# A change to a kernel

A Trainium2 kernel in raw Bass. Each change is traced through the code before it is run; then its result is given, and at the end why.

## The inputs

From the reference program:

~~~python
kernel_name = 'mk_conv_seq_d2_conv_nchw192_r2_618e9b'
~~~

The reference program's inputs, by name, type and shape:

~~~text
x: float32 [4, 96, 32, 32]
L0_conv_gamma: float32 [96]
L0_conv_beta: float32 [96]
L0_conv_W_in: float32 [96, 384]
L0_conv_conv_w: float32 [192, 4]
L0_conv_conv_b: float32 [192]
L0_conv_W_xproj: float32 [192, 38]
L0_conv_W_dt: float32 [6, 192]
L0_conv_b_dt: float32 [192]
L0_conv_A_log: float32 [192, 16]
L0_conv_D: float32 [192]
L0_conv_W_out: float32 [192, 96]
L1_conv_bn_gamma: float32 [96]
L1_conv_bn_beta: float32 [96]
L1_conv_qkv_w: float32 [288, 96]
L1_conv_qkv_b: float32 [288]
L1_conv_dm_w: float32 [49, 32, 7, 7]
L1_conv_dm_b: float32 [49]
L1_conv_rel_bias: float32 [49, 6]
L1_conv_proj_w: float32 [96, 96]
L1_conv_proj_b: float32 [96]
L1_conv_c1_w: float32 [384, 96]
L1_conv_c1_b: float32 [384]
L1_conv_c2_w: float32 [96, 384]
L1_conv_c2_b: float32 [96]
~~~

## The kernel

This version passes the check below. Parts that the changes do not touch are left out, as marked.

~~~python
from contextlib import ExitStack
import concourse.bass as bass
from concourse import mybir
import numpy as np
F32 = mybir.dt.float32
BF16 = mybir.dt.bfloat16
ALU = mybir.AluOpType
ACT = mybir.ActivationFunctionType
AX = mybir.AxisListType
B, C, H, W = 4, 96, 32, 32
L = H * W
HALF = L // 2
E_IN, N_ST, RANK, TAPS = 192, 16, 6, 4
PAD = TAPS - 1
E_LO, E_HI = 128, E_IN - 128
PAIR_ROWS = E_HI
LN_EPS = 1e-5
A_RING, H_RING, HC_RING, C_RING, SUM_LAG = 4, 4, 4, 4, 3
ROWS = 3 * 2 * N_ST + RANK
LOADS = [4, 7, 12, 8]
HEADS, HD, WIN = 6, 16, 7
K2 = WIN * WIN
R = WIN // 2
HP = H + 2 * R
# ... lines 25 to 37 stand in the diff
def scan_order(ap, direction):
    return ap if direction == 0 else ap[:, ::-1]
def cols(th, n=HALF):
    return slice(th * n, (th + 1) * n)
TILE_ORDER = [("L", 0, 0), ("L", 1, 0), ("H", 0, 0), ("L", 0, 1), ("L", 1, 1), ("H", 0, 1),
              ("L", 2, 0), ("H", 1, 0), ("L", 3, 0), ("L", 2, 1), ("H", 1, 1), ("L", 3, 1)]
# ... lines 44 to 94 left out
def mamba(nc, t, x1, early, bn_stats, bc_d):
    with ExitStack() as ctx:
        def sb(name, shape, dt=F32):
            return ctx.enter_context(nc.sbuf_tensor(name, shape, dt))
        def ps(name, shape):
            return ctx.enter_context(nc.psum_tensor(name, shape, F32))
        def sem(name):
            return ctx.enter_context(nc.semaphore(name))
# ... lines 103 to 140 left out
        job_done = sem("job_done")
        left_act = sem("left_act")
        left_dve = sem("left_dve")
# ... lines 144 to 175 left out
        def bank(*job):
            return f_ps[:, J(*job) % 2, :]
        def left(eng, n):
            same = [j for j in JOBS[:n] if (j[0] == "out") == (JOBS[n - 1][0] == "out")]
            eng.wait_ge(left_dve if JOBS[n - 1][0] == "out" else left_act, len(same))
# ... lines 181 to 185 left out
        def _(sp):
# ... lines 187 to 205 left out
            for group, done in zip(groups, loaded):
                for dst, src in group:
                    sp.dma_start(dst, src).then_inc(done, 16)
            for dst, src in early.loads:
                sp.dma_start(dst, src).then_inc(early.loaded, 16)
# ... lines 211 to 221 left out
            def load_b(k):
                i = POOL_UNITS.index(k)
                for b, d in tile_seqs(k // N_ST):
                    sp.wait_ge(c_stored[seq_slot(b, d)], 16 * (b // 2 + 1))
                if i >= B_RING:
                    sp.wait_ge(b_copied, i - B_RING + 1)
                replicate(b_rep, i % B_RING, k, 0, b_in[i % B_RING])
            for k in range(UNITS):
                tile, n = divmod(k, N_ST)
                if n == 0:
                    for b, d in tile_seqs(tile):
                        sp.wait_ge(c_stored[seq_slot(b, d)], 16 * (b // 2 + 1))
                if k >= C_RING:
                    sp.wait_ge(hc_done, k - C_RING + 1)
# ... lines 236 to 243 left out
        def _(pe):
            def free(n):
                if n > 2:
                    left(pe, n - 2)
            def norm_job(name, b, th):
                n = J(name, b, th)
                free(n)
                if name == "cen":
                    pe.matmul(bank(name, b, th)[0:C, :], center[:, 0, :], x1[:, b, cols(th)], start=True,
                              stop=True).then_inc(job_done, 1)
                else:
                    pe.wait_ge(squared, 2 * b + th + 1)
                    pe.matmul(bank(name, b, th)[0:C, :], center[:, 1, :], var[:, cols(th)], start=True,
                              stop=True).then_inc(job_done, 1)
            def conv_job(tile, th, j):
# ... lines 259 to 264 left out
                if kind == "L":
                    mm = pe.matmul(out, w_taps[:, j, 0:E_LO], xn[:, i, s:s + HALF], start=(j == 0),
                                   stop=(j == TAPS - 1))
                else:
                    for part in range(2):
                        mm = pe.matmul(out[E_HI * part:E_HI * part + E_HI, :], w_taps[:, j, E_LO:E_IN],
                                       xn[:, 2 * i + part, s:s + HALF], start=(j == 0), stop=(j == TAPS - 1))
                if j == TAPS - 1:
                    mm.then_inc(job_done, 1)
            def xp_job(b, d, th, part):
# ... lines 275 to 280 left out
                else:
                    pe.wait_ge(xr_ready, CONVS.index(high) + 1)
                    rows = tile_rows(high, b)
                    pe.matmul(out, w_x[rows, 1, :], xr_of(high)[rows, cols(th)], start=False,
                              stop=True).then_inc(job_done, 1)
            def dt_job(tile, th):
# ... lines 287 to 289 left out
                for b, d in tile_seqs(tile):
                    left(pe, J("xp", b, d, 1))
                    w = w_dt[rank, 0:E_LO] if kind_of(tile) == 0 else w_dt[rank, E_LO:E_IN]
                    mm = pe.matmul(bank("dt", tile, th)[tile_rows(tile, b), :], w,
                                   dbc[rank, seq_slot(b, d), cols(th)], start=True, stop=True)
                mm.then_inc(job_done, 1)
            def z_job(g, th):
# ... lines 297 to 299 left out
                for b, _ in tile_seqs(tile):
                    w = w_z[:, 0:E_LO] if kind_of(tile) == 0 else w_z[:, E_LO:E_IN]
                    mm = pe.matmul(bank("z", g, th)[tile_rows(tile, b), :], w,
                                   xn[:, b, PAD + th * HALF:PAD + th * HALF + HALF], start=True, stop=True)
                mm.then_inc(job_done, 1)
            def out_job(b, th, part):
# ... lines 306 to 308 left out
                rows = tile_rows(tile, b)
# ... lines 310 to 315 left out
                mm = pe.matmul(out[0:C, :], w_out[rows, kind_of(tile), :], y[rows, g % 3, cols(th)],
                               start=(part == 0), stop=(part == 1))
                if part == 1:
                    mm.then_inc(job_done, 1)
# ... lines 320 to 335 left out
            def spread_b(k):
# ... lines 337 to 344 left out
                for th in range(2):
                    for b, d in tile_seqs(tile):
                        rows = tile_rows(tile, b)
                        mm = pe.matmul(bu[rows, k % 2, cols(th)],
                                       pick[:, n:n + 1].to_broadcast([ROWS - RANK, rows.stop - rows.start]),
                                       st[:, seq_slot(b, d), cols(th)], start=True, stop=True)
                mm.then_inc(spread, 1)
            def sum_states(k):
# ... lines 353 to 374 left out
                for th in range(2):
                    mm = pe.matmul(y_ps[:, cols(th)], ident[:, :], hc[:, k % HC_RING, cols(th)],
# ... lines 377 to 418 left out
        def _(act):
# ... lines 420 to 432 left out
            def variance_left(b, th):
                leave(("var", b, th), var[:, cols(th)], bank("var", b, th)[0:C, :], ACT.Ln, bias=norm[:, 2:3])
                if th == 1:
                    left(act, J("var", b, 1))
                    nc.scalar.activation(var[:, :], var[:, :], ACT.Exp, scale=-0.5).then_inc(inverse, 1)
            def affine(b):
                act.wait_ge(scaled, b + 1)
                nc.scalar.activation(xi(b, cols(0, L)), xi(b, cols(0, L)), ACT.Identity, scale=norm[:, 0:1],
                                     bias=norm[:, 1:2]).then_inc(normalised, 1)
            def conv_left(tile, th):
                if th == 0 and tile in XR_BEFORE:
                    act.wait_ge(summed, N_ST * XR_BEFORE[tile] + SKIP_UNIT + 2)
                leave(("conv", tile, th), xr_of(tile)[:, cols(th)], bank("conv", tile, th),
                      bias=conv_b[:, kind_of(tile):kind_of(tile) + 1])
# ... lines 447 to 449 left out
            def xp_left(b, d, th):
                slot = seq_slot(b, d)
                if b >= 2 and th == 0:
                    act.wait_ge(c_stored[slot], 16)
                    act.wait_ge(st_done, SEQS.index((b - 2, d)) + 1)
                    act.wait_ge(job_done, J("dt", tile_of("H", 0, d), 1))
                leave(("xp", b, d, th), dbc[:, slot, cols(th)], bank("xp", b, d, th)[0:ROWS, :], ACT.Copy)
                if th == 1:
                    left(act, J("xp", b, d, 1))
                    act.dma_start(bc_d[2 * b + d], dbc[0:2 * N_ST, slot, :]).then_inc(c_stored[slot], 16)
                    if b >= 2:
                        act.wait_ge(spread, products_before(N_ST * (tile_of("H", 0, d) + 1)))
# ... lines 462 to 469 left out
            def dt_left(tile, th):
# ... lines 471 to 476 left out
                act.wait_ge(job_done, J("dt", tile, th))
                nc.scalar.activation(dt[:, tile % 2, cols(th)], bank("dt", tile, th), ACT.Relu,
                                     bias=b_dt[:, kind:kind + 1])
                nc.scalar.activation(t3[:, cols(th)], bank("dt", tile, th), ACT.Abs, bias=b_dt[:, kind:kind + 1])\
                    .then_inc(left_act, 1)
            def softplus(tile):
                left(act, J("dt", tile, 1))
                nc.scalar.activation(t3[:, :], t3[:, :], ACT.Exp, scale=-1.0).then_inc(soft_act, 1)
                act.wait_ge(soft_act, 4 * tile + 1)
                nc.scalar.activation(t4[:, :], t3[:, :], ACT.Ln, bias=1.0).then_inc(soft_act, 1)
                if tile >= 2:
                    act.wait_ge(bu_done, products_before(N_ST * (tile - 1)))
                nc.scalar.activation(u[:, tile % 2, :], t3[:, :], ACT.Identity, bias=1.0).then_inc(soft_act, 1)
# ... lines 490 to 522 left out
            def decay(k):
# ... lines 524 to 530 left out
                nc.scalar.activation(a[:, k % A_RING, :], dt[:, tile % 2, :], ACT.Exp,
                                     scale=a_neg[:, kind_of(tile), n:n + 1]).then_inc(exp_done, 1)
# ... lines 533 to 539 left out
            def copy_y(k):
                tile, n = divmod(k - SUM_LAG, N_ST)
                if n == 0 and 0 < tile <= N_TILES and TILE_ORDER[tile - 1][2] == 0:
                    g = 3 * ((tile - 1) // 6) + (tile - 1) % 3
                    act.wait_ge(summed, N_ST * tile)
                    if g >= 3:
                        for b, _ in tile_seqs(group_tiles(g - 3)[0]):
                            act.wait_ge(job_done, J("out", b, 1))
# ... lines 548 to 588 left out
        def scale_norm(engine, eng, b):
            eng.wait_ge(inverse, b + 1)
            engine.tensor_tensor(xn[:, b, PAD:PAD + L], xn[:, b, PAD:PAD + L], var[:, :], ALU.mult)\
                .then_inc(scaled, 1)
        def rest(engine, eng, i):
            b, d = SEQS[i]
            slot = seq_slot(b, d)
            eng.wait_ge(st_high, i + 1)
            eng.wait_ge(c_stored[slot], 16 * (b // 2 + 1))
            engine.tensor_tensor(dbc[0:96, slot, :], dbc[0:96, slot, :], st[:, slot, :], ALU.subtract)\
                .then_inc(st_rest, 1)
        def lowest(engine, eng, i):
            slot = seq_slot(*SEQS[i])
            eng.wait_ge(st_mid, 2 * i + 2)
            engine.tensor_tensor(st[0:32, slot, :], dbc[0:32, slot, :], mid[0:32, :], ALU.subtract)\
                .then_inc(st_done, 1)
        def soft_lost(engine, eng, tile):
            eng.wait_ge(soft_act, 4 * tile + 4)
            engine.tensor_tensor(t4[:, :], t4[:, :], u[:, tile % 2, :], ALU.subtract).then_inc(soft, 1)
        def soft_more(engine, eng, tile):
            eng.wait_ge(soft, 4 * tile + 1)
            engine.tensor_tensor(t4[:, :], t4[:, :], t3[:, :], ALU.add).then_inc(soft, 1)
        def soft_sum(engine, eng, tile):
            eng.wait_ge(soft, 4 * tile + 2)
            engine.tensor_tensor(dt[:, tile % 2, :], dt[:, tile % 2, :], t4[:, :], ALU.add).then_inc(soft, 1)
        def dt_times_x(engine, eng, tile):
            eng.wait_ge(soft, 4 * tile + 3)
            eng.wait_ge(xr_ready, CONVS.index(tile) + 1)
            engine.tensor_tensor(u[:, tile % 2, :], dt[:, tile % 2, :], xr_of(tile), ALU.mult).then_inc(soft, 1)
        @block.gpsimd
        def _(pool):
# ... lines 620 to 638 left out
            def read_out(k):
# ... lines 640 to 643 left out
                nc.gpsimd.tensor_tensor(hc[:, k % HC_RING, :], h[:, k % H_RING, :], c_rep[:, k % C_RING, :],
                                        ALU.mult).then_inc(hc_done, 1)
            def b_product(k):
# ... lines 647 to 651 left out
                nc.gpsimd.tensor_tensor(b_rep[:, i % B_RING, :], b_rep[:, i % B_RING, :], u[:, tile % 2, :],
                                        ALU.mult).then_inc(b_times_u, 1)
# ... lines 654 to 659 left out
        def _(dve):
            def add_out(b, th):
                dve.wait_ge(job_done, J("out", b, th))
                nc.vector.scalar_tensor_tensor(out=x1[:, b, cols(th)], in0=bank("out", b, th)[0:C, :], scalar=0.5,
                                               in1=x1[:, b, cols(th)], op0=ALU.mult, op1=ALU.add)\
                    .then_inc(left_dve, 1)
            def gate(g):
                dve.wait_ge(summed, N_ST * (group_tiles(g)[1] + 1))
                dve.wait_ge(z_ready, g + 1)
                nc.vector.tensor_tensor(y[:, g % 3, :], y_ps[:, :], z[:, :], ALU.mult).then_inc(gated, 1)
# ... lines 670 to 676 left out
            def scan(k):
# ... lines 678 to 685 left out
                nc.vector.tensor_tensor_scan(
                    scan_order(h[:, k % H_RING, :], d), scan_order(a[:, k % A_RING, :], d),
                    scan_order(bu[:, k % 2, :], d), 0.0, ALU.mult, ALU.add).then_inc(scanned, 1)
# ... lines 689 to 711 left out
            nc.vector.tensor_scalar(a_neg[:, :, :], a_neg[:, :, :], -1.0, None, ALU.mult).then_inc(set_up, 1)
# ... lines 713 to 730 left out
            nc.vector.tensor_tensor(hc[:, (UNITS - 1) % HC_RING, :], h[:, (UNITS - 1) % H_RING, :],
                                    c_rep[:, (UNITS - 1) % C_RING, :], ALU.mult).then_inc(hc_last, 1)
# ... lines 733 to 747 left out
            left(dve, len(JOBS))
def attention(nc, t, x1, early, bn_stats, scratch):
    scores_d, v_d, o_d = scratch
    with ExitStack() as ctx:
        def sb(name, shape, dt=F32):
            return ctx.enter_context(nc.sbuf_tensor(name, shape, dt))
        def ps(name, shape):
            return ctx.enter_context(nc.psum_tensor(name, shape, F32))
        def sem(name):
            return ctx.enter_context(nc.semaphore(name))
        qkv_w, qkv_b, qkv_scale, bn = early.qkv_w, early.qkv_b, early.qkv_scale, early.bn
        qkv_s = sb("qkv_s", [C, 3 * C])
        qkv_bias = sb("qkv_bias", [128, 3])
        bn_eps = sb("bn_eps", [C, 1])
        warm = sb("warm", [C, 1])
# ... lines 763 to 778 stand in the diff
        vw = sb("vw", [128, 2, HD, WIN, HP])
        prod_v = sb("prod_v", [128, WIN, HD, W])
        prod_p = sb("prod_p", [128, WIN, HD, W])
        acc_p = sb("acc_p", [128, HD, W])
        o_t = sb("o_t", [128, HD, W])
        o = sb("o", [C, L])
        up = sb("up", [128, 3, L])
        sc_ps = ps("sc_ps", [128, 2, HALF])
        e_ps = ps("e_ps", [128, 2 * HALF])
        acc_ps = ps("acc_ps", [128, 2 * HALF])
        mx = e_ps[:, 2 * HALF - W:]
        acc_v = acc_ps.rearrange("p (k c x) -> p k c x", k=2, x=W)
        g_ps = ps("g_ps", [128, G_BANKS, HALF])
        loaded = [sem(f"l1_loaded{i}") for i in range(2)]
        padded = sem("padded")
        zeroed = sem("zeroed")
        bn_step = sem("bn_step")
        rel_ready = sem("rel_ready")
# ... lines 797 to 803 stand in the diff
        v_stored = [sem(f"v_stored{b}") for b in range(B)]
        at_in = [sem(f"at_in{i}") for i in range(2)]
        vw_in = [sem(f"vw_in{i}") for i in range(2)]
        soft = sem("soft")
        less = sem("less")
# ... lines 809 to 817 left out
        def pv_before(j):
            return sum(5 * n + 2 for n in DVE_ROWS[:j])
        def row_start(j, r):
            return pv_before(j) + 5 * r
        def e_rows(lo, hi):
# ... lines 823 to 862 stand in the diff
            second = [(proj_w[:, :], t["proj_w"]), (proj_b[:, :], t["proj_b"]), (c1_w[:, :], t["c1_w"]),
                       (c1_b[:, :], t["c1_b"]), (c2_w[:, :, :], t["c2_w"]), (c2_b[:, :], t["c2_b"])]
            assert (len(first), len(second)) == L1_LOADS
            def load_weights(group, done):
# ... lines 867 to 876 stand in the diff
                             v[32:128, b % 2].rearrange("p y x -> p (y x)")).then_inc(v_stored[b], 16)
            def load_scores(p, th):
                j, rows = p // 2, slice(HALF * th, HALF * th + HALF)
                if j >= 2 and p % 2 == 0 and th == 0:
                    sp.wait_ge(pv, pv_before(j - 1))
                    sp.wait_ge(pp, pp_before(j - 1))
                sp.wait_ge(sc_stored[p % 2][th], 32 * (p // 2 + 1))
                for i in range(2):
                    y = 64 * (p % 2) + 32 * i + 16 * th
                    sp.dma_start(at[y:y + 16, j % 2, :, :],
                                 scores_d[2 * p + i, :, rows].rearrange("k (y x) -> y k x", x=W))\
                        .then_inc(at_in[j % 2], 16)
            def load_values(j):
                if j >= 2:
                    sp.wait_ge(pv, pv_before(j - 1))
                    sp.wait_ge(pp, pp_before(j - 1))
                for b in range(4 * j // HEADS, (4 * j + 3) // HEADS + 1):
                    sp.wait_ge(v_stored[b], 16)
                for i in range(4):
                    src = v_d[4 * j + i, 0]
                    win = bass.AP(src.tensor, src.offset, [[HP, H], [HP * HP, HD], [1, WIN * HP]])
                    sp.dma_start(vw[32 * i:32 * i + 32, j % 2].rearrange("p c r x -> p c (r x)"), win)\
                        .then_inc(vw_in[j % 2], 16)
            def store_o(j):
                sp.wait_ge(normed, j + 1)
                for i in range(4):
                    sp.dma_start(o_d[4 * j + i].rearrange("c (y x) -> y c x", x=W), o_t[32 * i:32 * i + 32, :, :])\
                        .then_inc(o_stored, 16)
            def load_o(b):
                sp.wait_ge(o_stored, 64 * ((HEADS * b + HEADS - 1) // 4 + 1))
                if b:
                    sp.wait_ge(job_done, JOB["mlp", b - 1, 1])
# ... lines 909 to 918 stand in the diff
                for th in range(2):
# ... lines 920 to 926 stand in the diff
                if p % 2 and j < TILES:
                    load_values(j)
                    if j >= 2:
                        store_o(j - 2)
                        if j - 2 == LAST_TILE[0]:
# ... lines 932 to 936 left out
            for b in range(B):
                for th in range(2):
                    left(sp, ("mlp", b, 8 + th))
                    sp.dma_start(t["out"][b][:, cols(th)], x1[:, b, cols(th)]).then_inc(out_s, 16)
            sp.wait_ge(out_s, 32 * B)
            sp.wait_ge(o_stored, 16 * IMAGES)
        @block.tensor
        def _(pe):
            def free(job):
                if job > G_BANKS:
                    left(pe, list(JOB)[job - G_BANKS - 1])
# ... lines 948 to 963 stand in the diff
                w = slice(0, 128) if i < 2 else slice(160, 288)
                pe.matmul(bank(n), qkv_s[:, w], x1[:, b, cols(i % 2)], start=True, stop=True).then_inc(job_done, 1)
            def four(th):
                n = JOB["four", th]
                free(n)
                for b in range(B):
                    mm = pe.matmul(bank(n)[32 * b:32 * b + 32, :], qkv_s[:, 128:160], x1[:, b, cols(th)], start=True,
# ... lines 971 to 990 stand in the diff
                free(n)
                if i < 2:
                    if i == 0:
                        pe.wait_ge(o_in, 16 * (b + 1))
                    pe.matmul(bank(n)[0:C, :], proj_w[:, :], o[:, cols(i)], start=True, stop=True)\
                        .then_inc(job_done, 1)
                elif i < 8:
                    m, th = (i - 2) % 3, (i - 2) // 3
                    left(pe, ("mlp", b, th))
                    pe.matmul(bank(n)[:, :], c1_w[:, 128 * m:128 * m + 128], x1[:, b, cols(th)], start=True,
                              stop=True).then_inc(job_done, 1)
                else:
                    th = i - 8
                    left(pe, ("mlp", b, 4 + 3 * th))
                    for m in range(3):
                        mm = pe.matmul(bank(n)[0:C, :], c2_w[:, m, :], up[:, m, cols(th)], start=(m == 0),
                                       stop=(m == 2))
                    mm.then_inc(job_done, 1)
# ... lines 1009 to 1027 stand in the diff
            pe.wait_ge(loaded[1], 16 * L1_LOADS[1])
            for b in range(B):
                for i in range(10):
                    mlp(b, i)
        @block.scalar
        def _(act):
# ... lines 1034 to 1078 stand in the diff
                nc.scalar.activation(at[:, j % 2, n:K2, :], at[:, j % 2, n:K2, :], ACT.Exp).then_inc(exped, 1)
                act.wait_ge(less, 2 * j + 2)
                if j:
                    act.wait_ge(pv, row_start(j - 1, DVE_ROWS[j - 1] - 1) + 1)
                nc.scalar.activation(e_rows(0, DVE_ROWS[j]), at[:, j % 2, 0:n, :], ACT.Exp).then_inc(e_copied, 1)
            def mlp(b):
                for i in range(2, 8):
                    n = JOB["mlp", b, i]
                    m, th = (i - 2) % 3, (i - 2) // 3
                    act.wait_ge(job_done, n)
                    nc.scalar.activation(up[:, m, cols(th)], g_ps[:, n % G_BANKS, :], ACT.Gelu,
                                         bias=c1_b[:, m:m + 1]).then_inc(left_act, 1)
# ... lines 1091 to 1115 stand in the diff
                mlp(b)
        def product(engine, j, dy, lo, hi, e, prod):
            win = vw[:, j % 2, :, dy, :]
            shifted = bass.AP(win.tensor, win.offset + lo, [list(win.ap[0]), [1, hi - lo], [WIN * HP, HD], [1, W]])
            return engine.tensor_tensor(prod, shifted, e[:, lo:hi].unsqueeze(2).broadcast_to([128, hi - lo, HD, W]),
                                        ALU.mult)
        def fold_p(pool, j, base, first):
            for n, (lo, hi) in enumerate((((0, 3), (4, 7)), ((0, 2), (2, 4)))):
                pool.wait_ge(pp, base + n)
                nc.gpsimd.tensor_tensor(prod_p[:, lo[0]:lo[1]], prod_p[:, lo[0]:lo[1]], prod_p[:, hi[0]:hi[1]],
                                        ALU.add).then_inc(pp, 1)
            pool.wait_ge(pp, base + 2)
            if first:
                if j:
                    pool.wait_ge(normed, j)
                nc.gpsimd.tensor_tensor(acc_p[:, :, :], prod_p[:, 0], prod_p[:, 1], ALU.add).then_inc(pp, 1)
                return
            nc.gpsimd.tensor_tensor(prod_p[:, 0], prod_p[:, 0], prod_p[:, 1], ALU.add).then_inc(pp, 1)
            pool.wait_ge(pp, base + 3)
            nc.gpsimd.tensor_tensor(acc_p[:, :, :], acc_p[:, :, :], prod_p[:, 0], ALU.add).then_inc(pp, 1)
# ... lines 1136 to 1149 stand in the diff
                for n, dy in enumerate(range(DVE_ROWS[j], WIN)):
                    base = pp_before(j) + max(5 * n - 1, 0)
                    if base:
                        pool.wait_ge(pp, base)
                    product(nc.gpsimd, j, dy, 0, WIN, at[:, j % 2, WIN * dy:WIN * dy + WIN, :],
                            prod_p[:, :, :, :]).then_inc(pp, 1)
                    fold_p(pool, j, base + 1, n == 0)
        @block.vector
        def _(dve):
            for n in range(2 * B - 2, 2 * B):
                nc.vector.bn_stats(bn_stats[:, n, :], x1[:, n // 2, cols(n % 2)]).then_inc(bn_step, 1)
            nc.vector.memset(bn_eps[:, :], BN_EPS)
            dve.wait_ge(bn_step, 2)
            nc.vector.bn_aggr(bn_mv[:, :], bn_stats[:, :, :]).then_inc(bn_step, 1)
            dve.wait_ge(bn_step, BN_VAR + 1)
            nc.vector.reciprocal(bn_scale[:, :], bn_scale[:, :]).then_inc(bn_step, 1)
            dve.wait_ge(early.loaded, 16 * len(early.loads))
# ... lines 1167 to 1184 stand in the diff
                n = JOB["mlp", b, i]
                bias = proj_b if i < 2 else c2_b
                dve.wait_ge(job_done, n)
                if i >= 8:
                    left(dve, ("mlp", b, i - 8))
                nc.vector.scalar_tensor_tensor(out=x1[:, b, cols(i % 2)], in0=g_ps[0:C, n % G_BANKS, :],
                                               scalar=bias[:, 0:1], in1=x1[:, b, cols(i % 2)],
                                               op0=ALU.add, op1=ALU.add).then_inc(left_dve, 1)
            def maximum(j):
# ... lines 1194 to 1199 left out
                n = WIN * DVE_ROWS[j]
                for rows in (slice(n, K2), slice(0, n)):
# ... lines 1202 to 1204 left out
            def row(j, dy):
# ... lines 1206 to 1209 left out
                if dy == 0:
                    if j:
                        dve.wait_ge(normed, j)
                    product(nc.vector, j, dy, 0, 2, e, acc_v).then_inc(pv, 1)
                    product(nc.vector, j, dy, 2, WIN, e, prod_v[:, 2:]).then_inc(pv, 1)
                    n = 2
                else:
                    product(nc.vector, j, dy, 0, WIN, e, prod_v[:, :, :, :]).then_inc(pv, 1)
# ... lines 1218 to 1221 left out
                for k in range(2 * n - 2, WIN - 1, 2):
                    dve.wait_ge(pv, base + n)
                    nc.vector.tensor_tensor(acc_v, acc_v, prod_v[:, k:k + 2], ALU.add).then_inc(pv, 1)
                    n += 1
                dve.wait_ge(pv, base + n)
                nc.vector.tensor_tensor(acc_v[:, 0], acc_v[:, 0], prod_v[:, WIN - 1], ALU.add).then_inc(pv, 1)
            def tile(j):
# ... lines 1229 to 1231 left out
                for dy in range(DVE_ROWS[j]):
                    row(j, dy)
                    if dy == 0:
                        n = WIN * DVE_ROWS[j]
                        nc.vector.tensor_reduce(den[:, 0, :], at[:, j % 2, n:K2].rearrange("p k x -> p x k"), AX.X,
                                                ALU.add).then_inc(soft, 1)
                        nc.vector.tensor_reduce(den[:, 1, :], e_rows(0, DVE_ROWS[j]).rearrange("p k x -> p x k"), AX.X,
                                                ALU.add).then_inc(soft, 1)
                        dve.wait_ge(soft, 5 * j + 3)
                        nc.vector.tensor_tensor(den[:, 0, :], den[:, 0, :], den[:, 1, :], ALU.add).then_inc(soft, 1)
# ... lines 1242 to 1248 left out
                nc.vector.tensor_tensor(acc_p[:, :, :], acc_p[:, :, :], acc_v[:, 1], ALU.add).then_inc(pv, 1)
                dve.wait_ge(pv, base + 1)
                nc.vector.tensor_tensor(acc_v[:, 0], acc_v[:, 0], acc_p[:, :, :], ALU.add).then_inc(pv, 1)
# ... lines 1252 to 1255 left out
                nc.vector.tensor_tensor(o_t[:, :, :], acc_v[:, 0],
                                        den[:, 1, :].unsqueeze(1).broadcast_to([128, HD, W]),
                                        ALU.mult).then_inc(normed, 1)
# ... lines 1259 to 1265 left out
        def sb(name, shape):
            return ctx.enter_context(nc.sbuf_tensor(name, shape, F32))
        self.qkv_w, self.qkv_b, self.qkv_scale = sb("qkv_w", [C, 3 * C]), sb("qkv_b", [128, 3]), sb("qkv_scale", [128, 3])
# ... lines 1269 to 1275 left out
def program(nc, t):
    scratch = (nc.dram_tensor("scores_d", (IMAGES, K2, L), F32, kind="Internal").ap(),
               nc.dram_tensor("v_d", (IMAGES, HD, HP * HP), F32, kind="Internal").ap(),
               nc.dram_tensor("o_d", (IMAGES, HD, L), F32, kind="Internal").ap())
    with ExitStack() as ctx:
        x1 = ctx.enter_context(nc.sbuf_tensor("x1", [C, B, L], F32))
# ... lines 1282 to 1285 left out
def constants():
    center = np.stack([np.eye(C) - 1.0 / C, np.full((C, C), 1.0 / C)], 1)
    q_scale = np.ones((128, 3))
    q_scale[:, 0:2] = np.tile(np.repeat([HD ** -0.5, 1.0], HD), 4)[:, None]
    q_scale[0:HD, 2] = HD ** -0.5
    return {"center": center, "ident": np.eye(128), "pick": np.tile(np.eye(2 * N_ST, N_ST), (3, 1)),
            "qkv_scale": q_scale}
def kernel(**inputs):
# ... lines 1294 to 1296 left out
    def col(v):
        return v.reshape(-1, 1)
    order = [s * C + hd * HD + c for hd in range(HEADS) for s in range(2) for c in range(HD)] + \
        list(range(2 * C, 3 * C))
    xp_order = 3 * list(range(RANK, RANK + 2 * N_ST)) + list(range(RANK))
    arrays = {
        "x": g["x"].reshape(B, C, L), "gamma": col(g["gamma"]), "beta": col(g["beta"]), "W_in": g["W_in"],
        "conv_w": g["conv_w"].T.reshape(1, TAPS * E_IN), "conv_b": col(g["conv_b"]), "W_xproj": g["W_xproj"][:, xp_order],
        "W_dt": g["W_dt"], "b_dt": col(g["b_dt"]), "D": col(g["D"]), "W_out": g["W_out"],
# ... lines 1306 to 1312 stand in the diff
    }
    arrays.update({k: v.astype(np.float32) for k, v in constants().items()})
    nc = _bacc.Bacc("TRN2", target_bir_lowering=False, num_devices=1)
    t, feed = {}, {}
    for name, v in arrays.items():
        v = np.ascontiguousarray(v)
        feed[f"in_{name}"] = v
        t[name] = nc.dram_tensor(f"in_{name}", v.shape, F32, kind="ExternalInput").ap()
# ... lines 1321 to 1323 left out
    return r.results[0]["out_x"].reshape(B, C, H, W)
~~~

## The check

Each version is built for the chip and then run in the instruction-level simulator with its race detector on. The run must end, and the outputs must be finite and agree with the reference within bounds. A version can fail by a data race, a semaphore race, a deadlock, NaN or inf, wrong values, a read of memory that it has not written, or a refusal by the build. The simulator fills memory that was never written with NaN and refuses most reads of bytes that still belong to an earlier tile.

## Change 1, to the kernel above

~~~diff
--- before.py
+++ after.py
@@ -25,13 +25,16 @@
 IMAGES = B * HEADS
 PAIRS = IMAGES // 2
 TILES = IMAGES // 4
-X4_ROWS = H + 3
+QW = W + R
+QN = R + H * QW + 1
+XH_ROWS = H - 1
 DX_ORDER = (R, 0, 1, 2, 4, 5, 6)
-X4_RING = 6
+XV_RING, XH_RING = 4, 6
 G_BANKS = 2
+FIRST_UP = 6
 BN_EPS = 1e-5
-BN_VAR, BN_DONE = 3, 9
-L1_LOADS = (6, 6)
+BN_VAR, BN_FIRST, BN_DONE = 3, 7, 10
+L1_LOADS = (7, 6)
 DVE_ROWS = (4, 4, 4, 4, 4, 4)
 DVE_MLP = {(4, 3): ((0, 0),), (5, 0): ((0, 8),), (5, 1): ((1, 0),), (5, 2): ((1, 8),), (5, 3): ((2, 0),)}
 LAST_TILE = [(HEADS * b + HEADS - 1) // 4 for b in range(B)]
@@ -763,16 +766,17 @@
         bn_mv = sb("bn_mv", [C, nc.vector.BN_AGGR_DIM])
         bn_scale, bn_shift = sb("bn_scale", [C, 1]), sb("bn_shift", [C, 1])
         w_up = sb("w_up", [128, WIN, 64])
-        w_low = sb("w_low", [96, WIN, 64])
+        w_side = sb("w_side", [128, R, 2, 64])
         rel = sb("rel", [128, HEADS // 2])
         dm_b = sb("dm_b", [128, 1])
         proj_w, proj_b = sb("proj_w", [C, C]), sb("proj_b", [C, 1])
         c1_w, c1_b = sb("c1_w", [C, 4 * C]), sb("c1_b", [128, 3])
         c2_w, c2_b = sb("c2_w", [128, 3, C]), sb("c2_b", [C, 1])
-        qk = sb("qk", [128, 2, 2, HP, W])
-        qk4 = sb("qk4", [128, HP, W])
+        qk = sb("qk", [128, 2, 2, QN])
+        qk4 = sb("qk4", [128, QN])
         v = sb("v", [128, 2, HP, HP])
-        x4 = sb("x4", [128, X4_RING, X4_ROWS, W])
+        xv = sb("xv", [128, XV_RING, H, W])
+        xh = sb("xh", [128, XH_RING, XH_ROWS, QW])
         sc = sb("sc", [128, 2, L])
         at = sb("at", [128, 2, K2, W])
         den = sb("den", [128, 2, W])
@@ -797,7 +801,11 @@
         job_done = sem("g_done")
         left_act = sem("left_act")
         left_dve = sem("left_dve")
-        x4_in = [sem(f"x4_in{i}") for i in range(X4_RING // 2)]
+        bias_done = sem("bias_done")
+        bias_left = sem("bias_left")
+        xh_in = [sem(f"xh_in{i}") for i in range(XH_RING // 2)]
+        xv_first = sem("xv_first")
+        xv_done = sem("xv_done")
         scored = sem("scored")
         sc_out = sem("sc_out")
         sc_stored = [[sem(f"sc_stored{i}_{th}") for th in range(2)] for i in range(2)]
@@ -823,40 +831,46 @@
             return e_ps[:, WIN * W * lo:WIN * W * hi].rearrange("p (k x) -> p k x", x=W)
         def pp_before(j):
             return sum(5 * (WIN - n) - 1 for n in DVE_ROWS[:j])
-        def put_image(eng, image):
+        def grid(flat):
+            return flat[:, R:R + H * QW].rearrange("p (y x) -> p y x", x=QW)[:, :, 0:W]
+        def bias_of(m):
+            column = HALF + m if m else 0
+            return acc_ps[:, column:column + 1]
+        def image_of(image):
             b, hd = divmod(image, HEADS)
+            if hd < 4:
+                return ("qkv", b, 1), qk[32 * hd:32 * hd + 32, 0, b % 2, :]
+            if hd == 4:
+                return ("four", 1), qk4[32 * b:32 * b + 32, :]
+            return ("qkv", b, 3), qk[0:32, 1, b % 2, :]
+        def put_side(eng, image):
             p = image // 2
-            if hd < 4:
-                left(eng, ("qkv", b, 1))
-                src = qk[32 * hd:32 * hd + 32, 0, b % 2]
-            elif hd == 4:
-                left(eng, ("four", 1))
-                src = qk4[32 * b:32 * b + 32]
-            else:
-                left(eng, ("qkv", b, 3))
-                src = qk[0:32, 1, b % 2]
-            if p >= X4_RING // 2:
-                eng.wait_ge(scored, 2 * (p - X4_RING // 2) + 2)
+            name, src = image_of(image)
+            left(eng, name)
+            if p >= XH_RING // 2:
+                eng.wait_ge(scored, 2 * (p - XH_RING // 2) + 2)
             for j in range(4):
-                rows = X4_ROWS if j < 3 else H
-                eng.dma_start(x4[32 * j:32 * j + 32, image % X4_RING, 0:rows, :],
-                              src[:, j:j + rows, :])\
-                    .then_inc(x4_in[p % (X4_RING // 2)], 16)
+                eng.dma_start(xh[32 * j:32 * j + 32, image % XH_RING].rearrange("p y x -> p (y x)"),
+                              src[:, QW + j:QW + j + XH_ROWS * QW])\
+                    .then_inc(xh_in[p % (XH_RING // 2)], 16)
+        def up_copy(image, j):
+            rows = H - R + j
+            return xv[32 * j:32 * j + 32, image % XV_RING, H - rows:H, :], grid(image_of(image)[1])[:, 0:rows, :]
         def job_list():
-            seq = [("bias", 0), ("qkv", 0, 0), ("qkv", 0, 1), ("bias", 1), ("four", 0), ("four", 1), ("bias", 2),
-                   ("qkv", 0, 2), ("qkv", 0, 3)]
+            seq = [("qkv", 0, 0), ("qkv", 0, 1), ("four", 0), ("four", 1), ("qkv", 0, 2), ("qkv", 0, 3)]
             seq += [("qkv", b, i) for b in range(1, B) for i in range(4)]
             seq += [("mlp", b, i) for b in range(B) for i in range(10)]
             return {name: n + 1 for n, name in enumerate(seq)}
         JOB = job_list()
         def by_dve(name):
-            return name[0] == "bias" or name[0] == "mlp" and name[2] not in range(2, 8)
+            return name[0] == "mlp" and name[2] not in range(2, 8)
         def left(eng, name):
             mine = [n for n in JOB if by_dve(n) == by_dve(name)]
             eng.wait_ge(left_dve if by_dve(name) else left_act, mine.index(name) + 1)
         @block.sync
         def _(sp):
-            first = [(w_up[:, :, 0:K2], t["dm_w"][0:128]), (w_low[:, :, 0:K2], t["dm_w"][128:224])]
+            first = [(w_up[:, :, 0:K2], t["dm_up"]), (w_side[:, :, 0, 0:K2], t["dm_side"][0:128]),
+                     (w_side[0:96, :, 1, 0:K2], t["dm_side"][128:224])]
             for i in range(2):
                 rows = slice(64 * i, 64 * i + K2)
                 first += [(rel[rows, :], t["rel_bias"][:, i::2]), (dm_b[rows, :], t["dm_b"])]
@@ -867,10 +881,10 @@
                 with nc.allow_non_contiguous_dma(reason="small weights"):
                     for dst, src in group:
                         sp.dma_start(dst, src).then_inc(done, 16)
-            def put_x4(p):
+            def put_pair(p):
                 for i in range(2):
-                    if i == 0 or p > 1:
-                        put_image(sp, 2 * p + i)
+                    if i == 0 or p > 0:
+                        put_side(sp, 2 * p + i)
             def store_v(b):
                 left(sp, ("qkv", b, 3))
                 sp.dma_start(v_d[HEADS * b:HEADS * (b + 1)].rearrange("i c n -> (i c) n"),
@@ -909,10 +923,10 @@
                 sp.dma_start(o[:, :], o_d[HEADS * b:HEADS * (b + 1)].rearrange("i c n -> (i c) n")).then_inc(o_in, 16)
             sp.wait_ge(padded, 1)
             load_weights(first, loaded[0])
-            put_x4(0)
-            put_x4(1)
+            put_pair(0)
+            put_pair(1)
             load_weights(second, loaded[1])
-            put_x4(2)
+            put_pair(2)
             store_v(0)
             load_values(0)
             for p in range(PAIRS):
@@ -920,7 +934,7 @@
                     load_scores(p, th)
                 for n in ((), (p + 2, p + 3), (p + 3,))[p % 3]:
                     if n < PAIRS:
-                        put_x4(n)
+                        put_pair(n)
                 if p % 3 == 1 and p // 3 + 1 < B:
                     store_v(p // 3 + 1)
                 j = (p + 1) // 2
@@ -948,16 +962,15 @@
             def bank(job):
                 return g_ps[:, job % G_BANKS, :]
             def bias(m):
-                n = JOB["bias", m]
-                free(n)
+                out = bias_of(m)
                 if m == 1:
                     for b in range(B):
-                        mm = pe.matmul(bank(n)[32 * b:32 * b + 32, 0:1], qkv_w[:, 128:160], bn_shift[:, :], start=True,
+                        mm = pe.matmul(out[32 * b:32 * b + 32, :], qkv_w[:, 128:160], bn_shift[:, :], start=True,
                                        stop=True)
                 else:
                     w = slice(0, 128) if m == 0 else slice(160, 288)
-                    mm = pe.matmul(bank(n)[:, 0:1], qkv_w[:, w], bn_shift[:, :], start=True, stop=True)
-                mm.then_inc(job_done, 1)
+                    mm = pe.matmul(out, qkv_w[:, w], bn_shift[:, :], start=True, stop=True)
+                mm.then_inc(bias_done, 1)
             def qkv(b, i):
                 n = JOB["qkv", b, i]
                 free(n)
@@ -971,20 +984,29 @@
                                    stop=True)
                 mm.then_inc(job_done, 1)
             def score(p):
-                pe.wait_ge(x4_in[p % 3], 16 * 8 * (p // 3 + 1))
+                pe.wait_ge(xh_in[p % 3], 16 * 8 * (p // 3 + 1))
+                if p == 0:
+                    pe.wait_ge(xv_first, FIRST_UP)
+                pe.wait_ge(xv_done, 4 * (2 * p + 2) - FIRST_UP)
+                taps = [(w_up[:, dx, :], dx, None) for dx in DX_ORDER] + \
+                    [(w_side[0:96 if i else 128, dy - R - 1, i, :], 4 * i, dy) for dy in range(R + 1, WIN) for i in range(2)]
                 for th in range(2):
                     if p >= 1:
                         pe.wait_ge(sc_out, 2 * (p - 1) + th + 1)
-                    taps = [(w_up, 128, 0, dx) for dx in DX_ORDER] + [(w_low, 96, 4, dx) for dx in reversed(DX_ORDER)]
-                    for n, (w, rows, y0, dx) in enumerate(taps):
-                        lo, hi = max(R - dx, 0), min(W + R - dx, W)
-                        height = 15 if th == 1 and y0 == 4 else 16
-                        y = 16 * th + y0
+                    for n, (w, dx, dy) in enumerate(taps):
                         for i in range(2):
                             out = sc_ps[64 * i:64 * i + 64, th, :].rearrange("p (y x) -> p y x", x=W)
-                            mm = pe.matmul(out[:, 0:height, lo:hi], w[:, dx, :],
-                                           x4[0:rows, (2 * p + i) % X4_RING, y:y + height, dx + lo - R:dx + hi - R],
-                                           start=(n == 0), stop=(n == len(taps) - 1))
+                            if dy is None:
+                                lo, hi = max(R - dx, 0), min(W + R - dx, W)
+                                out = out[:, :, lo:hi]
+                                moving = xv[:, (2 * p + i) % XV_RING, 16 * th:16 * th + 16, dx + lo - R:dx + hi - R]
+                            else:
+                                wide = W if dx == 0 else W - 1
+                                y = 16 * th + dy - R - 1
+                                height = min(16, XH_ROWS - y)
+                                out = out[:, 0:height, 0:wide]
+                                moving = xh[0:w.shape[0], (2 * p + i) % XH_RING, y:y + height, dx:dx + wide]
+                            mm = pe.matmul(out, w, moving, start=(n == 0), stop=(n == len(taps) - 1))
                     mm.then_inc(scored, 1)
             def mlp(b, i):
                 n = JOB["mlp", b, i]
@@ -1009,19 +1031,21 @@
             pe.wait_ge(early.loaded, 16 * len(early.loads))
             for th in range(3):
                 pe.matmul(sc_ps[0:C, th % 2, :], qkv_w[:, 0:C], x1[:, 0, 0:HALF], start=True, stop=True)
+            pe.wait_ge(bn_step, BN_FIRST)
+            qkv(0, 0)
             pe.wait_ge(bn_step, BN_DONE)
             bias(0)
-            for i in range(2):
-                qkv(0, i)
-            bias(1)
+            qkv(0, 1)
+            for m in range(1, 3):
+                bias(m)
             for th in range(2):
                 four(th)
-            bias(2)
-            for i in range(2, 4):
-                qkv(0, i)
             pe.wait_ge(loaded[0], 16 * L1_LOADS[0])
             for p in range(PAIRS):
                 score(p)
+                if p == 0:
+                    for i in range(2, 4):
+                        qkv(0, i)
                 if p % 3 == 1 and p // 3 + 1 < B:
                     for i in range(4):
                         qkv(p // 3 + 1, i)
@@ -1034,45 +1058,51 @@
             def qkv(b, i):
                 n = JOB["qkv", b, i]
                 th = i % 2
-                rows = slice(R + 16 * th, R + 16 * th + 16)
+                rows = slice(16 * th, 16 * th + 16)
                 act.wait_ge(job_done, n)
                 src = g_ps[:, n % G_BANKS, :].rearrange("p (y x) -> p y x", x=W)
                 if i < 2:
                     if b >= 2 and i == 0:
-                        for s in x4_in:
+                        for s in xh_in:
                             act.wait_ge(s, 16 * 8 * (b - 1))
-                    nc.scalar.activation(qk[:, 0, b % 2, rows, :], src, ACT.Identity, bias=qkv_bias[:, 0:1],
-                                         scale=qkv_scale[:, 0:1]).then_inc(left_act, 1)
+                    nc.scalar.activation(grid(qk[:, 0, b % 2, :])[:, rows, :], src, ACT.Identity,
+                                         bias=qkv_bias[:, 0:1], scale=qkv_scale[:, 0:1]).then_inc(left_act, 1)
                     return
                 if b >= 2 and th == 0:
                     act.wait_ge(v_stored[b - 2], 16)
-                nc.scalar.activation(qk[0:32, 1, b % 2, rows, :], src[0:32], ACT.Identity, bias=qkv_bias[0:32, 2:3],
-                                     scale=qkv_scale[0:32, 2:3])
+                nc.scalar.activation(grid(qk[0:32, 1, b % 2, :])[:, rows, :], src[0:32], ACT.Identity,
+                                     bias=qkv_bias[0:32, 2:3], scale=qkv_scale[0:32, 2:3])
+                if b == 0 and th == 0:
+                    act.wait_ge(zeroed, 2)
                 for part in (slice(32, 64), slice(64, 128)):
-                    last = nc.scalar.activation(v[part, b % 2, rows, R:R + W], src[part], ACT.Identity,
+                    last = nc.scalar.activation(v[part, b % 2, R + 16 * th:R + 16 * th + 16, R:R + W], src[part], ACT.Identity,
                                                 bias=qkv_bias[part, 2:3], scale=qkv_scale[part, 2:3])
                 last.then_inc(left_act, 1)
             def four(th):
                 n = JOB["four", th]
                 act.wait_ge(job_done, n)
-                nc.scalar.activation(qk4[:, R + 16 * th:R + 16 * th + 16, :],
+                nc.scalar.activation(grid(qk4)[:, 16 * th:16 * th + 16, :],
                                      g_ps[:, n % G_BANKS, :].rearrange("p (y x) -> p y x", x=W), ACT.Identity,
                                      bias=qkv_bias[:, 1:2], scale=qkv_scale[:, 1:2]).then_inc(left_act, 1)
-            def store_scores(p):
-                if p == 0:
-                    act.wait_ge(rel_ready, 1)
-                for th in range(2):
-                    act.wait_ge(scored, 2 * p + th + 1)
-                    if p >= 2:
-                        act.wait_ge(sc_stored[p % 2][th], 32 * (p // 2))
-                    nc.scalar.activation(sc[:, p % 2, cols(th)], sc_ps[:, th, :], ACT.Identity,
-                                         bias=rel[:, p % 3:p % 3 + 1]).then_inc(sc_out, 1)
-                    act.wait_ge(sc_out, 2 * p + th + 1)
-                    for i in range(2):
-                        act.dma_start(scores_d[2 * p + i, :, cols(th)], sc[64 * i:64 * i + K2, p % 2, cols(th)])\
-                            .then_inc(sc_stored[p % 2][th], 16)
-                    if p % 2 == 0 and p and th == 0 and (p - 1) % 3 != 1:
-                        exps(p // 2 - 1)
+            def copy_up(image, copies):
+                if image >= IMAGES:
+                    return
+                left(act, image_of(image)[0])
+                if image >= XV_RING:
+                    act.wait_ge(scored, 2 * ((image - XV_RING) // 2) + 2)
+                for j in copies:
+                    out, src = up_copy(image, j)
+                    nc.scalar.activation(out, src, ACT.Identity).then_inc(xv_done, 1)
+            def store_scores(p, th):
+                act.wait_ge(scored, 2 * p + th + 1)
+                if p >= 2:
+                    act.wait_ge(sc_stored[p % 2][th], 32 * (p // 2))
+                nc.scalar.activation(sc[:, p % 2, cols(th)], sc_ps[:, th, :], ACT.Identity,
+                                     bias=rel[:, p % 3:p % 3 + 1]).then_inc(sc_out, 1)
+                act.wait_ge(sc_out, 2 * p + th + 1)
+                for i in range(2):
+                    act.dma_start(scores_d[2 * p + i, :, cols(th)], sc[64 * i:64 * i + K2, p % 2, cols(th)])\
+                        .then_inc(sc_stored[p % 2][th], 16)
             def exps(j):
                 n = WIN * DVE_ROWS[j]
                 act.wait_ge(less, 2 * j + 1)
@@ -1091,25 +1121,32 @@
             act.wait_ge(bn_step, BN_VAR)
             nc.scalar.activation(bn_scale[:, :], bn_mv[:, 1:2], ACT.Sqrt, bias=bn_eps[:, :]).then_inc(bn_step, 1)
             nc.scalar.activation(warm[:, :], bn_eps[:, :], ACT.Exp)
-            act.wait_ge(zeroed, 2)
-            act.wait_ge(left_dve, 1)
+            act.wait_ge(zeroed, 1)
+            act.wait_ge(bias_left, 1)
             for i in range(2):
                 qkv(0, i)
-            put_image(act, 1)
-            act.wait_ge(left_dve, 2)
+            put_side(act, 1)
+            copy_up(1, range(FIRST_UP - 4, 4))
+            act.wait_ge(bias_left, 3)
             for th in range(2):
                 four(th)
-            act.wait_ge(left_dve, 3)
-            for i in range(2, 4):
-                qkv(0, i)
-            put_image(act, 3)
+            copy_up(2, range(4))
+            act.wait_ge(rel_ready, 1)
             for p in range(PAIRS):
-                store_scores(p)
+                store_scores(p, 0)
+                if p % 2 == 0 and p and (p - 1) % 3 != 1:
+                    exps(p // 2 - 1)
+                copy_up(2 * p + 3, range(4))
+                store_scores(p, 1)
+                if p == 0:
+                    for i in range(2, 4):
+                        qkv(0, i)
                 if p % 3 == 1 and p // 3 + 1 < B:
                     for i in range(4):
                         qkv(p // 3 + 1, i)
                     if p % 2:
                         exps(p // 2)
+                copy_up(2 * p + 4, range(4))
             for b in range(B):
                 if b == 1:
                     exps(TILES - 1)
@@ -1136,14 +1173,18 @@
         @block.gpsimd
         def _(pool):
             nc.gpsimd.memset(w_up[:, :, :], 0.0)
-            nc.gpsimd.memset(w_low[:, :, :], 0.0)
+            nc.gpsimd.memset(w_side[:, :, :, :], 0.0)
             nc.gpsimd.memset(rel[:, :], 0.0)
             nc.gpsimd.memset(dm_b[:, :], 0.0).then_inc(padded, 1)
-            rows = qk.rearrange("p m b y x -> p (m b) y x")
-            for lo in (0, R + H):
-                nc.gpsimd.memset(rows[:, :, lo:lo + R, :], 0.0)
-                nc.gpsimd.memset(qk4[:, lo:lo + R, :], 0.0)
-            nc.gpsimd.memset(v[:, :, :, :], 0.0).then_inc(zeroed, 2)
+            rows = qk.rearrange("p m b n -> p (m b) n")
+            nc.gpsimd.memset(rows[:, :, 0:R], 0.0)
+            for m in range(2):
+                nc.gpsimd.memset(qk[:, m, :, R:R + H * QW].rearrange("p b (y x) -> p b y x", x=QW)[:, :, :, W:], 0.0)
+            nc.gpsimd.memset(qk4[:, 0:R], 0.0)
+            nc.gpsimd.memset(qk4[:, R:R + H * QW].rearrange("p (y x) -> p y x", x=QW)[:, :, W:], 0.0)
+            nc.gpsimd.memset(xv[:, :, 0:R, :], 0.0).then_inc(zeroed, 1)
+            pool.wait_ge(bn_step, BN_DONE)
+            nc.gpsimd.memset(v[:, :, :, :], 0.0).then_inc(zeroed, 1)
             for j in range(TILES):
                 pool.wait_ge(exped, j + 1)
                 pool.wait_ge(vw_in[j % 2], 64 * (j // 2 + 1))
@@ -1167,18 +1208,25 @@
             dve.wait_ge(bn_step, BN_VAR + 2)
             nc.vector.tensor_tensor(bn_scale[:, :], bn_scale[:, :], bn[:, 0:1], ALU.mult).then_inc(bn_step, 1)
             dve.wait_ge(bn_step, BN_VAR + 3)
+            nc.vector.tensor_scalar(qkv_s[:, 0:128], qkv_w[:, 0:128], bn_scale[:, 0:1], None, ALU.mult)\
+                .then_inc(bn_step, 1)
             nc.vector.tensor_tensor(bn_shift[:, :], bn_mv[:, 0:1], bn_scale[:, :], ALU.mult).then_inc(bn_step, 1)
-            dve.wait_ge(bn_step, BN_VAR + 4)
+            dve.wait_ge(bn_step, BN_VAR + 5)
             nc.vector.tensor_tensor(bn_shift[:, :], bn[:, 1:2], bn_shift[:, :], ALU.subtract).then_inc(bn_step, 1)
-            nc.vector.tensor_scalar(qkv_s[:, :], qkv_w[:, :], bn_scale[:, 0:1], None, ALU.mult).then_inc(bn_step, 1)
+            nc.vector.tensor_scalar(qkv_s[:, 128:], qkv_w[:, 128:], bn_scale[:, 0:1], None, ALU.mult)\
+                .then_inc(bn_step, 1)
             def bias(m):
-                n = JOB["bias", m]
-                dve.wait_ge(job_done, n)
-                nc.vector.scalar_tensor_tensor(out=qkv_bias[:, m:m + 1], in0=g_ps[:, n % G_BANKS, 0:1],
+                dve.wait_ge(bias_done, 3 if m else 1)
+                nc.vector.scalar_tensor_tensor(out=qkv_bias[:, m:m + 1], in0=bias_of(m),
                                                scalar=qkv_b[:, m:m + 1], in1=qkv_scale[:, m:m + 1],
-                                               op0=ALU.add, op1=ALU.mult).then_inc(left_dve, 1)
+                                               op0=ALU.add, op1=ALU.mult).then_inc(bias_left, 1)
             for m in range(3):
                 bias(m)
+            left(dve, ("qkv", 0, 1))
+            dve.wait_ge(zeroed, 1)
+            for n in range(FIRST_UP):
+                out, src = up_copy(*divmod(n, 4))
+                nc.vector.tensor_copy(out, src).then_inc(xv_first, 1)
             dve.wait_ge(loaded[0], 16 * L1_LOADS[0])
             nc.vector.tensor_scalar(rel[:, :], rel[:, :], dm_b[:, 0:1], None, ALU.add).then_inc(rel_ready, 1)
             def mlp_out(b, i):
@@ -1306,7 +1354,8 @@
         "A_log": g["A_log"],
         "bn_gamma": col(g["bn_gamma"]), "bn_beta": col(g["bn_beta"]),
         "qkv_w": g["qkv_w"][order].T, "qkv_b": col(g["qkv_b"][order]),
-        "dm_w": g["dm_w"].transpose(2, 1, 3, 0).reshape(WIN * 2 * HD, WIN, K2), "dm_b": col(g["dm_b"]),
+        "dm_up": g["dm_w"].transpose(2, 1, 3, 0)[:R + 1].reshape((R + 1) * 2 * HD, WIN, K2),
+        "dm_side": g["dm_w"].transpose(3, 1, 2, 0)[:, :, R + 1:].reshape(WIN * 2 * HD, R, K2), "dm_b": col(g["dm_b"]),
         "rel_bias": g["rel_bias"], "proj_w": g["proj_w"].T, "proj_b": col(g["proj_b"]),
         "c1_w": g["c1_w"].T, "c1_b": g["c1_b"].reshape(3, 128).T,
         "c2_w": g["c2_w"].T.reshape(3, 128, C).transpose(1, 0, 2), "c2_b": col(g["c2_b"]),
~~~

### Trace

1. The diff, in order.
- Constants: QW=35, QN=1124, XH_ROWS=31, rings of 4 (xv) and 6 (xh), FIRST_UP=6, BN_FIRST=7, BN_DONE=10, L1_LOADS (7,6).
- SBUF: w_low becomes w_side; qk and qk4 are padded flat rows; x4 becomes xv and xh.
- Semaphores: bias_done, bias_left, xh_in, xv_first, xv_done.
- Helpers: grid, bias_of (columns of acc_ps), image_of, put_side, up_copy; bias leaves JOB and by_dve.
- SP: seven first loads; put_pair.
- PE: bias into acc_ps, new taps in score, new job order.
- ACT: qkv and four write grids, copy_up, store_scores per half, new start-up.
- Pool: new memsets; v is zeroed after BN_DONE.
- DVE: qkv_s is split, bias semaphores, six first copies.
- Host: dm_up, dm_side.

2. Flat layout. grid places pixel (Y,X) at 3+35Y+X, with columns 32..34 as pads. `src[:, QW + j:QW + j + XH_ROWS * QW]` reads 35+j to 35+j+1085; for j=3 that is 38..1122. Is index 1123, which no memset covers, ever read? The last index read is 1122, a zeroed pad of row 31. Negative X lands in the previous row's pads. The bounds close.

3. Side taps. xh[j,y,x] holds pixel (y+1, x+j-3). Offset 0 with 128 partitions gives kernel columns 0..3; offset 4 with 96 partitions gives 4..6. With offset 4 the slice is 4:35, and output column 31 would read only pads, so width 31 loses nothing. y=16th+dy-4: for th=1 it is 16,17,18 with heights 15,14,13; the omitted rows lie below the image. dm_side is transposed to [kx,cin,ky,cout], sliced to ky 4..6 and reshaped to (224,3,49), which matches `w_side[..., dy - R - 1, i, :]`.

4. Upper taps. up_copy puts grid rows 0..28+j into xv rows 3-j..31, so xv[j,y] is pixel row y+j-3, kernel row j. dm_up is ky 0..3. The rows above come from `memset(xv[:, :, 0:R, :], 0.0)`; each ring reuse writes the same extents, so the zeros remain. DX_ORDER begins with dx=3, lo=0, hi=32, so the start matmul covers all 512 columns. The two images of a pair use different quadrants of the bank, so each start clears its own bits, as the Trainium skill's PSUM page states.

5. Zero ordering. ACT waits `zeroed, 1` before qkv(0,0); that increment is on the xv memset, the last of its group. Could qk pads on another Q7 core be unfinished? Each core finishes its share in order, and completion needs all eight, so earlier shares are done. SP's DMAs follow left_act, hence follow ACT's wait. DVE waits `zeroed, 1` itself. v's second increment comes after BN_DONE, and ACT waits 2 before its first v write.

6. BN counts: bn_stats 2, aggr 3, Sqrt 4, reciprocal 5, scale 6, first qkv_s 7, shift product 8, subtract 9, remaining qkv_s 10. PE's wait for 7 gives columns 0..127 for qkv(0,0). The subtract waits 8. PE's bias waits 10. These agree.

7. Bias in acc_ps. bias 0 is column 0 of bank 0; biases 1 and 2 are columns 513 and 514 of bank 1. Does DVE reading bias 0 collide with PE writing 1 and 2? Different banks. DVE waits `3 if m else 1`, so bank 1 is read only after both writes. The start of bias 2 clears bits, not the data at 513. acc_v is written later by DVE itself. ACT waits bias_left 1 for qkv(0,0..1) and 3 before four. This closes.

8. Jobs: qkv00=1, qkv01=2, four=3,4, qkv02=5, qkv03=6. PE issues 1,2,3,4, score(0), 5,6; ACT retires in that order. Job 5 frees on left_act 3, already given. left_dve now counts only mlp outputs, and left recomputes from JOB.

9. Copy counts. DVE makes six: image 0's four, image 1's j=0,1. ACT makes image 1's j=2,3, then image 2. score(0) needs xv_done 2 and xv_first 6; score(1) needs 10 = 2+4+4, through image 3. A middle trip, p=4: copy_up(11), then qkv(2,*), then copy_up(12), whose source is now written. Last: p=10 copies image 23, and images from 24 return.

10. Ring reuse. copy_up(2p+3) waits scored 2p; copy_up(2p+4) waits 2p+2, after store_scores(p,1) has waited the same. Neither waits on a later score. For xh, pair p waits scored 2(p-3)+2, and xh_in gets 2x4x16=128 per pair, matching PE. Pair p+3 cannot increment before PE has passed pair p's wait, so no foreign increment meets it. Pair 0 is image 0 from SP and image 1 from ACT.

11. Is qk overwritten early? qkv(2,0) at p=4 waits each xh_in for 128: pairs 0..2, all of batch 0. ACT's own copies have passed image 11. DVE's early reads precede xv_first, which precedes score(0) and scored. qkv(3) waits 256, with copies past image 17.

12. Cycles. put_pair(2) on SP waits for qkv(0,3), after score(0); score(0) needs image 0 from SP, image 1 from ACT, DVE's six copies and loaded[0], none of which waits for qkv(0,3). rel_ready needs DVE copies after qkv(0,1), already retired. Does score(p+1) now wait on exps through copy_up? At p=4, exps(1) needs pairs 2 and 3 loaded; SP reaches load_scores(3) without needing score(5). At p=1, exps(0) needs load_scores(1), issued before put 3. At p=10, exps(4) needs pairs 8 and 9, loaded at SP's p=8 and p=9 after tile 2's output. No loop.

13. Operands. Copies move 32 partitions between starts at quadrant boundaries on ACT and DVE; the skill's VectorE model treats input and output start quadrants separately. DVE's copies have one input. Pool touches only SBUF.

14. SBUF. xv+xh is 42,424 bytes against 26,880; qk and qk4 shrink by 1,840, w_side by 256, so growth is 13,448. Named tensors in attention add to 188,200; with x1's 16,384, qkv_w's 1,152 and small ones the sum is about 206,700, under about 212,992 with 6 KiB left. Lines 1282 to 1285 are unprinted, so the total is not exact.

15. Weighing: no fault was followed to a failure. The riskiest new access is the shared xv ring written by DVE and ACT and read by PE; it closes with `pe.wait_ge(xv_first, FIRST_UP)`, `pe.wait_ge(xv_done, 4 * (2 * p + 2) - FIRST_UP)` and the scored wait in copy_up. The remaining doubt is the SBUF margin. The forecast is a pass.

Verdict before the run: it passes the check (chance of passing: 86 in 100).

### Result

The version passed the check.

## Why change 1 passed

A near version failed with a data race:

~~~text
PsumBankConflict: PSUM bank conflict (core 0): DVE READ(acc_ps) and the earlier PE WRITE(acc_ps) both use PSUM bank 4, partitions 0-31, and nothing orders them: the earlier instruction is PE instruction #1111 and engine DVE is only synchronized with PE instructions through #1105.
Prior Instruction I-5893 :  PE Matmult out=[dt.float32@acc_ps_set+2:[[1024, 128], [1, 1]]] in=[dt.float32@bn_shift_set:[[1, 96], [1, 1]], dt.float32@qkv_w_set+160:[[288, 96], [1, 128]]] start_tensor_calc=True stop_tensor_calc=True tile_size=(128, 128) tile_position=(0, 0)  update:S[bias_done]++1
[cut]
~~~

From that version to this one:

~~~diff
--- before.py
+++ after.py
@@ -834,4 +834,7 @@
         def grid(flat):
             return flat[:, R:R + H * QW].rearrange("p (y x) -> p y x", x=QW)[:, :, 0:W]
+        def bias_of(m):
+            column = HALF + m if m else 0
+            return acc_ps[:, column:column + 1]
         def image_of(image):
             b, hd = divmod(image, HEADS)
@@ -960,5 +963,5 @@
                 return g_ps[:, job % G_BANKS, :]
             def bias(m):
-                out = acc_ps[:, m:m + 1]
+                out = bias_of(m)
                 if m == 1:
                     for b in range(B):
@@ -1214,6 +1217,6 @@
                 .then_inc(bn_step, 1)
             def bias(m):
-                dve.wait_ge(bias_done, m + 1)
-                nc.vector.scalar_tensor_tensor(out=qkv_bias[:, m:m + 1], in0=acc_ps[:, m:m + 1],
+                dve.wait_ge(bias_done, 3 if m else 1)
+                nc.vector.scalar_tensor_tensor(out=qkv_bias[:, m:m + 1], in0=bias_of(m),
                                                scalar=qkv_b[:, m:m + 1], in1=qkv_scale[:, m:m + 1],
                                                op0=ALU.add, op1=ALU.mult).then_inc(bias_left, 1)
~~~

The easiest place to break was the new home of the three bias columns. `bias(m)` on PE writes one column each into `acc_ps`, and DVE reads each column with `scalar_tensor_tensor`, the first while PE may still be writing the next. The PSUM page's rule is that two engines must be kept apart by bank and quadrant, not by address.

In the near version all three columns were `acc_ps[:, m:m + 1]`, in one 2 KiB bank, and DVE waited only `dve.wait_ge(bias_done, m + 1)`. The message names a DVE read of `acc_ps` in bank 4, partitions 0-31, against the PE matmul that writes `acc_ps_set+2`, the column of bias 2; DVE was synchronized with PE only through #1105, while the matmul is #1111. Which earlier column DVE was reading is not printed; likely 0, since #1105 is six before #1111 and five matmuls, that of `qkv(0, 1)` and the four of bias 1, stand between the matmuls of bias 0 and bias 2.

This version sets `column = HALF + m if m else 0`. Column 0 stays in the first bank, and columns 513 and 514 fall in the second, since a bank holds 512 fp32 values. `dve.wait_ge(bias_done, 3 if m else 1)` then lets DVE read the first bank while PE fills the second, and touch the second only after the matmuls of both biases there (four for bias 1, one for bias 2) are done. A simulator pass does not show the chip run.

The trace in hindsight. The forecast was right. Step 7 decided it: it placed bias 0 in bank 0 and biases 1 and 2 in bank 1 of `acc_ps`, and tied DVE's wait of 3 to both writes, which is what the near version lacked. Recounts agree: QN is 3+32·35+1=1124, the last index read is 1122, `bn_step` runs to 10, pair 0 needs 2 plus 6 copies. Step 14 rested on left-out lines for its total, as it said; the result settles that the build had room. The result also settles step 12's order of waits for the simulator.

To carry over. When small matmul results read by another engine are moved into a shared PSUM tensor, check for each read that every matmul into that bank and quadrant is either already waited for or ordered after the read, even where the columns differ.
